# A change to a kernel

A Trainium2 kernel in raw Bass. Each change is traced through the code before it is run; then its result is given, and at the end why.

## The inputs

The reference program's inputs, by name, type and shape:

~~~text
x: float32 [1250, 768]
src: int32 [41250]
dst: int32 [41250]
L0_gnn_W_fc: float32 [64, 64]
L0_gnn_attn_l: float32 [12, 64]
L0_gnn_attn_r: float32 [12, 64]
L0_gnn_W_res: float32 [64, 64]
L0_mix_w_qkv: float32 [768, 2304]
L0_mix_w_proj: float32 [768, 768]
L0_mix_b_proj: float32 [768]
L0_ffn_Wg: float32 [3, 768]
L0_ffn_W1: float32 [3, 768, 384]
L0_ffn_b1: float32 [3, 384]
L0_ffn_W2: float32 [3, 384, 768]
L0_ffn_b2: float32 [3, 768]
L1_gnn_W: float32 [768, 768]
L1_gnn_b: float32 [768]
L1_mix_W_qkv: float32 [768, 2304]
L1_mix_b_qkv: float32 [2304]
L1_mix_W_proj: float32 [768, 768]
L1_mix_b_proj: float32 [768]
L1_ffn_ln1_g: float32 [768]
L1_ffn_ln1_b: float32 [768]
L1_ffn_qkv_w: float32 [768, 2304]
L1_ffn_qkv_b: float32 [2304]
L1_ffn_proj_w: float32 [768, 768]
L1_ffn_proj_b: float32 [768]
L1_ffn_ln2_g: float32 [768]
L1_ffn_ln2_b: float32 [768]
L1_ffn_gate_w: float32 [768, 8]
L1_ffn_w1: float32 [8, 768, 384]
L1_ffn_b1: float32 [8, 384]
L1_ffn_w2: float32 [8, 384, 768]
L1_ffn_b2: float32 [8, 768]
~~~

## The kernel

This version passes the check below. Parts that the changes do not touch are left out, as marked.

~~~python
from contextlib import ExitStack
import concourse.bass as bass
from concourse import mybir
F32 = mybir.dt.float32
F16 = mybir.dt.float16
F32R = mybir.dt.float32r
BF16 = mybir.dt.bfloat16
I32 = mybir.dt.int32
ALU = mybir.AluOpType
ACT = mybir.ActivationFunctionType
AX_X = mybir.AxisListType.X
P = 128
N = 1250
D = 768
KT = D // P
TT = 125
NT = N // TT
H = 12
E = 41250
# ... lines 20 to 23 left out
BIG = 3.0e38
# ... lines 25 to 48 left out
def stage_adjacency(nc, g, src, dst):
    g.new_stage()
    with ExitStack() as c:
# ... lines 52 to 64 left out
        before = g.sb(c, "before", [NT, NT], F32)
# ... lines 66 to 69 left out
        SLOTS = 2
# ... lines 71 to 82 left out
        used = g.sem("adj_onehots_used")
# ... lines 84 to 91 left out
        with nc.Block() as block:
# ... lines 93 to 99 left out
            def _(pool):
# ... lines 101 to 111 left out
                with pool.Fori(0, NT) as b:
                    pool.wait_ge(staged_s, b + 1)
                    pool.sem_inc(mask_turn, 1)
                    pool.tensor_scalar(no_edge_row, staged[:, :], 0.5, -BIG, ALU.is_lt, ALU.mult).then_inc(masked_s, 1)
                    pool.wait_ge(masked_s, b + 2)
                    pool.tensor_copy(g.no_edge[:, bass.ds(b, 1)].squeeze(1), no_edge_row).then_inc(mask_kept, 1)
                    pool.wait_ge(mask_kept, b + 1)
            @block.vector
            def _(dve):
# ... lines 121 to 138 left out
                dve.scalar_tensor_tensor(out=touches[:, :], in0=range_rows[:, 1], scalar=block_lo[:, 0:1],
                                         in1=touches[:, :], op0=ALU.is_ge, op1=ALU.mult).then_inc(vec, 1)
                dve.wait_ge(vec, 9)
                dve.tensor_tensor(range_rows[:, :, :], tile_idf[:, :, :], wide(touches[:, :], 2), ALU.mult).then_inc(vec, 1)
# ... lines 143 to 145 left out
                dve.tensor_scalar(first_last[:, 2:3], first_last[:, 1:2], -1.0, float(ES), ALU.mult, ALU.add).then_inc(cnt, 1)
# ... lines 147 to 160 left out
                dve.sem_inc(used, SLOTS)
                with dve.Fori(0, NT) as b:
# ... lines 163 to 165 left out
                    with dve.Fori(lo, hi) as i:
                        t = nc.s_assert_within(dve.snap(i + shift), 0, ES - 1)
                        slot = dve.snap(i % SLOTS)
                        dve.wait_ge(used, i + 1)
# ... lines 170 to 190 left out
            def _(pe):
# ... lines 192 to 205 left out
                with pe.Fori(0, NT) as b:
# ... lines 207 to 212 left out
                    with pe.Fori(lo, hi) as i:
# ... lines 214 to 220 left out
                        op.then_inc(used, 1)
# ... lines 222 to 262 left out
def stage_store(nc, g, out, add=None):
# ... lines 264 to 302 left out
def stage_norm(nc, g, name, src, dst, gamma=None, beta=None, acc=None):
    g.new_stage()
    with ExitStack() as c:
# ... lines 306 to 322 left out
        with nc.Block() as block:
            if gamma is not None:
# ... lines 325 to 329 left out
            def _(pe):
# ... lines 331 to 335 left out
                for n, (c0, w) in enumerate(CHUNKS):
                    total(n, lambda k: src[:, k, c0:c0 + w], n, summed)
# ... lines 338 to 341 left out
            def _(act):
                def to_mean(n):
# ... lines 344 to 347 left out
                    act.activation(mean[:, n % 2, 0:w], ps[n][:, 0:w], ACT.Copy, scale=1.0 / D).then_inc(meaned, 1)
                def to_square(n):
# ... lines 350 to 353 left out
                    act.activation(square[:, n % 2, :, 0:w], dst[:, :, c0:c0 + w], ACT.Square).then_inc(squared, 1)
                def to_std(n):
# ... lines 356 to 359 left out
                    act.activation(std[:, n % 2, 0:w], ps[3 + n][:, 0:w], ACT.Sqrt, bias=g.eps5[:, 0:1],
                                   scale=1.0 / D).then_inc(rooted, 1)
# ... lines 362 to 369 left out
                if gamma is not None:
                    act.wait_ge(gb_loaded, 32)
                    act.wait_ge(scaled, n_ch)
                    for k in range(KT):
                        act.activation(dst[:, k, :], dst[:, k, :], ACT.Identity, bias=gb[:, 1, k:k + 1], scale=gb[:, 0, k:k + 1])
            @block.vector
            def _(dve):
                if acc is not None:
                    dve.tensor_tensor(acc[:, :, :], acc[:, :, :], src[:, :, :], ALU.add).then_inc(acc_added, 1)
                    dve.wait_ge(acc_added, 1)
                for n, (c0, w) in enumerate(CHUNKS):
                    dve.wait_ge(meaned, n + 1)
                    dve.tensor_tensor(dst[:, :, c0:c0 + w], src[:, :, c0:c0 + w], wide(mean[:, n % 2, 0:w], KT),
                                      ALU.subtract).then_inc(centred, 1)
                for n, (c0, w) in enumerate(CHUNKS):
# ... lines 385 to 390 left out
                    dve.tensor_tensor(dst[:, :, c0:c0 + w], dst[:, :, c0:c0 + w], wide(rstd[:, n % 2, 0:w], KT),
                                      ALU.mult).then_inc(scaled, 1)
def stage_gat_project(nc, g, W):
    g.new_stage()
    with ExitStack() as c:
# ... lines 396 to 415 left out
        with nc.Block() as block:
# ... lines 417 to 421 left out
            def _(sp):
                sp.wait_ge(cleared, 2)
                for n, w in enumerate((W["L0_gnn_W_fc"], W["L0_gnn_W_res"])):
                    for h in range(2):
                        sp.dma_start(w_rows[64 * h:64 * h + 64, n, 64 * h:64 * h + 64], w).then_inc(loaded, 16)
                for n, a in enumerate((W["L0_gnn_attn_l"], W["L0_gnn_attn_r"])):
                    sp.dma_start(attn_rows[:, n], a.rearrange("(p h) e -> p (h e)", h=2)).then_inc(loaded, 16)
                sp.dma_start(g.counts_dram, g.counts_T[:, :, :]).then_inc(spilled, 16)
# ... lines 430 to 434 left out
            def _(pe):
# ... lines 436 to 445 left out
                for t in range(NT):
                    if t >= 3:
                        pe.wait_ge(ft_kept, t - 2)
                    for k in range(KT):
                        op = pe.matmul(ps[2 * (t % 3) + k // 3][0:TT, (k % 3) * (P + 4):(k % 3 + 1) * (P + 4)],
                                       g.y_T[:, k, t * TT:(t + 1) * TT], rhs[:, k], start=True, stop=True)
                    op.then_inc(projected, 1)
                for t in range(NT):
# ... lines 454 to 456 left out
                    pe.transpose(ps[6 + t % 2][0:H, 0:TT], g.a_cols[:, t, 0], g.ident[0:TT, 0:TT]).then_inc(a_turned, 1)
            @block.vector
            def _(dve):
# ... lines 460 to 470 left out
                for t in range(NT):
                    dve.wait_ge(projected, t + 1)
                    for h in range(2):
                        part = ps[2 * (t % 3) + h][0:TT, 0:3 * (P + 4)].rearrange("p (k j) -> p k j", k=3)
                        for n in range(2):
                            op = dve.tensor_copy(g.a_cols[:, t, n, 6 * h:6 * h + 6].rearrange("p (k j) -> p k j", k=3),
# ... lines 477 to 489 left out
def stage_gat_rows(nc, g):
    g.new_stage()
    with ExitStack() as c:
# ... lines 493 to 501 left out
        with nc.Block() as block:
# ... lines 503 to 508 left out
            def _(dve):
                a1, a2 = g.a_cols[:, :, 0], g.a_cols[:, :, 1]
                dve.tensor_tensor(e_sum[:, :, :], a2, g.a1_max[:, :, :], ALU.add).then_inc(chain, 1)
                dve.wait_ge(chain, 1)
                dve.scalar_tensor_tensor(out=e_max[:, :, :], in0=e_sum[:, :, :], scalar=0.2, in1=e_sum[:, :, :],
                                         op0=ALU.mult, op1=ALU.max).then_inc(chain, 1)
                dve.wait_ge(chain, 2)
                dve.tensor_tensor(uv[:, :, 0], a2, e_max[:, :, :], ALU.subtract).then_inc(chain, 1)
                dve.scalar_tensor_tensor(out=uv[:, :, 1], in0=a2, scalar=0.2, in1=e_max[:, :, :],
                                         op0=ALU.mult, op1=ALU.subtract).then_inc(chain, 1)
                dve.tensor_scalar(g.a1_fifth[:, :, :], a1, 0.2, None, ALU.mult).then_inc(chain, 1)
# ... lines 520 to 527 left out
                        pe.wait_ge(row_kept, t - 1)
                    pe.transpose(ps[t % 2][0:2 * H, 0:TT], uv[:, t].rearrange("p n h -> p (n h)"),
                                 g.ident[0:TT, 0:TT]).then_inc(turned, 1)
def stage_gat_attend(nc, g):
# ... lines 532 to 539 stand in the diff
        v_wide = g.sb(c, "v_wide", [TT, 2, N], F32)
        ft_one = g.sb(c, "ft_one", [TT, 2, NT, P], F32)
        ring = g.sb(c, "gat_ring", [TT, SLOTS, N], F32)
        den = g.sb(c, "gat_den", [P, N], F32)
        agg = g.sb(c, "gat_agg", [P, N], F32)
# ... lines 545 to 556 stand in the diff
        inv_s = g.sem("gata_inverted")
        mean_s = g.sem("gata_normed")
        res_s = g.sem("gata_residual")
        res_added = g.sem("gata_residual_added")
# ... lines 561 to 569 left out
        with nc.Block() as block:
            @block.sync
            def _(sp):
                for h in range(2):
                    for wide_t, o in ((u_wide, 0), (v_wide, H)):
                        sp.dma_start(wide_t[:, h], g.uv_dram[h + o:h + o + 1, :].partition_broadcast(TT)).then_inc(uv_loaded[h], 16)
                with sp.Fori(1, KT) as p:
                    for h in range(2):
                        sp.wait_ge(high_s, n2 * p - n2 + NT * (h + 1))
                        for wide_t, o in ((u_wide, 0), (v_wide, H)):
                            sp.dma_start(wide_t[:, h], g.uv_dram[bass.ds(p * 2 + h + o, 1), :].partition_broadcast(TT)).then_inc(uv_loaded[h], 16)
            @block.gpsimd
            def _(pool):
                def wait(sem, value):
                    pool.wait_ge(sem, value)
                    pool.sem_inc(pool_turn, 1)
                def load_ft(p, h):
                    ftp = g.ft[:, :, bass.ds(p, 1), :].squeeze(2)
                    pool.tensor_copy(ft_one[:, h, :, own[h]], ftp[:, :, own[h]]).then_inc(ft_s, 1)
                def body(p, q):
                    for i in range(n2):
                        if i == 0:
                            wait(used, n2 * p + SLOTS)
                            load_ft(p, 1)
# ... lines 594 to 602 stand in the diff
                load_ft(0, 0)
                pairs(pool, body)
            @block.scalar
            def _(act):
                act.sem_inc(taken, 2)
                def lower(p, i):
                    h, j = i // NT, i % NT
# ... lines 610 to 616 stand in the diff
                    for n, (c0, w) in enumerate(CHUNKS):
                        act.activation(den[own[h], c0:c0 + w], ps[3 * h + n][other[h], 0:w], ACT.Copy)
                        op = act.activation(agg[own[h], c0:c0 + w], ps[3 * h + n][own[h], 0:w], ACT.Copy)
                    op.then_inc(taken, 1)
# ... lines 621 to 631 stand in the diff
                    take(p, 0)
                pairs(act, body)
                take(KT - 1, 1)
            @block.vector
            def _(dve):
                dve.sem_inc(used, SLOTS)
# ... lines 638 to 645 left out
                def norm(q):
                    dve.wait_ge(inv_s, 3 * q + 3)
                    dve.tensor_tensor(agg[:, :], agg[:, :], den[:, :], ALU.mult).then_inc(mean_s, 1)
# ... lines 649 to 653 left out
                def add(q):
                    dve.wait_ge(res_added, 3 * q + 4)
                    xq = g.x_T[:, bass.ds(q, 1), :].squeeze(1)
                    dve.scalar_tensor_tensor(out=xq, in0=agg[:, :], scalar=0.0, in1=xq, op0=ALU.max, op1=ALU.add).then_inc(added, 1)
                def body(p, q):
# ... lines 659 to 678 stand in the diff
                            if i == 11:
                                norm(q)
                            if i in (12, 14, 17):
                                add_residual(q, {12: 0, 14: 1, 17: 2}[i])
# ... lines 683 to 692 left out
            def _(pe):
                def residual(q, n):
                    c0, w = CHUNKS[n]
                    pe.wait_ge(res_added, 3 * q + (2 if n == 2 else 1))
                    pe.matmul(ps[6 + n % 2][:, 0:w], g.w_res[:, :], g.y_T[:, bass.ds(q, 1), c0:c0 + w].squeeze(1),
                              start=True, stop=True).then_inc(res_s, 1)
                def body(p, q):
                    for i in range(n2):
                        h, j = i // NT, i % NT
# ... lines 702 to 711 stand in the diff
                        op.then_inc(used, 1)
                        if q is not None and i in (2, 12):
                            for n in ((0, 1) if i == 2 else (2,)):
# ... lines 715 to 719 left out
def project_T(pe, banks, w, src):
    for k in range(KT):
        for n, (c0, wd) in enumerate(CHUNKS):
            op = pe.matmul(banks[n][:, 0:wd], w[:, k], src[:, k, c0:c0 + wd], start=(k == 0), stop=(k == KT - 1))
    return op
def stage_mix0(nc, g, w_qkv, src, o_T, spare):
    g.new_stage()
    with ExitStack() as c:
# ... lines 728 to 768 left out
        n2 = 2 * NT
        with nc.Block() as block:
            @block.sync
            def _(sp):
                with sp.Fori(0, KT) as p:
                    sp.wait_ge(w_used, p + 1)
                    for n in range(3):
                        sp.dma_start(w[:, :, n], w_qkv.rearrange("(k f) (n m) -> f k n m", f=P, n=3)[:, :, n, bass.ds(p * P, P)]).then_inc(loaded, 16)
                    for h in range(2):
                        sp.wait_ge(maxed, n2 * p + 1)
                        sp.dma_start(a1_wide[:, h], g.a1_dram[bass.ds(2 * p + h, 1), :].partition_broadcast(TT)).then_inc(wide_s[h], 16)
# ... lines 780 to 786 left out
            def _(pe):
                pe.wait_ge(ones_s, 1)
                with pe.Fori(0, KT) as p:
                    pe.wait_ge(loaded, 48 * p + 48)
                    pe.wait_ge(taken, 3 * p + 1)
                    project_T(pe, ps[0:3], w[:, :, 0], src).then_inc(projected, 1)
                    for t in range(NT):
                        for kk in range(KT):
                            op = pe.matmul(ps[3 + t // 2][0:TT, (t % 2) * 256:(t % 2) * 256 + 256],
                                           src[:, kk, t * TT:(t + 1) * TT], w[:, kk, 1:3, :],
# ... lines 797 to 823 left out
            def _(dve):
                with dve.Fori(0, KT) as p:
                    def most(k0, k1):
                        for i in range(k0, k1):
# ... lines 828 to 830 left out
                            dve.wait_ge(maxed, n2 * p + i + 1)
                            dve.sem_inc(max_turn, 1)
                            dve.tensor_tensor_reduce(masked[:, :], a1_wide[:, h], g.no_edge[:, b], 1.0, -BIG,
# ... lines 834 to 854 left out
                    for n in range(2):
                        dve.tensor_tensor(kv[:, n], ps[3][:, n * P:(n + 1) * P], g.pair_mask[:, :], ALU.mult).then_inc(kv_s, 1)
                    most(17, n2)
                    dve.wait_ge(maxed, n2 * p + n2 + 1)
                    dve.tensor_copy(g.a1_max[:, :, bass.ds(2 * p, 2)], pair_max[:, :, :]).then_inc(max_kept, 1)
# ... lines 860 to 862 left out
                    for n, (c0, wd) in enumerate(CHUNKS):
                        dve.wait_ge(inv_s, 3 * p + n + 1)
                        op = dve.tensor_tensor(o_T[:, bass.ds(p, 1), c0:c0 + wd].squeeze(1), q_low[:, c0:c0 + wd], inv[:, c0:c0 + wd], ALU.mult)
                    op.then_inc(done, 1)
# ... lines 867 to 873 stand in the diff
        bias_sb = g.sb(c, f"{name}_bias", [P, mt], F32)
        bias_x = g.sb(c, f"{name}_bias_x", [P, mt], F32)
        t_sb = g.sb(c, f"{name}_t", [P, N], F32) if add_to is not None else None
        loaded = [g.sem(f"{name}_w_loaded{i}") for i in range(2)]
        bias_loaded = g.sem(f"{name}_bias_loaded")
        bias_s = g.sem(f"{name}_bias_scaled")
        summed = g.sem(f"{name}_summed")
# ... lines 881 to 886 stand in the diff
            def _(sp):
                if expert is None:
                    w_of, b_of = w, bias
                else:
                    e = sp.value_load(expert, min_val=0, max_val=w.shape[0] - 1)
                    w_of = w[bass.ds(e, 1)].squeeze(0)
                    b_of = bias[bass.ds(e, 1)].squeeze(0)
# ... lines 894 to 896 left out
                for m in range(1, mt):
# ... lines 898 to 900 left out
                if refill is not None:
                    sp.dma_start(*refill).then_inc(refilled, 16)
                    sp.wait_ge(refilled, 16)
            @block.tensor
            def _(pe):
                for m in range(mt):
# ... lines 907 to 909 left out
                    for k in range(kt):
                        for n, (c0, wd) in enumerate(CHUNKS):
                            op = pe.matmul(ps[3 * (m % 2) + n][:, 0:wd], w_sb[:, m % 2, k], src[:, k, c0:c0 + wd],
                                           start=(k == 0), stop=(k == kt - 1))
                    op.then_inc(summed, 1)
            @block.scalar
            def _(act):
                act.wait_ge(bias_loaded, 16)
                act.activation(bias_x[:, :], bias_sb[:, :], ACT.Copy, scale=scale).then_inc(bias_s, 1)
                act.wait_ge(bias_s, 1)
                for m in range(mt):
                    act.wait_ge(summed, m + 1)
                    if add_to is not None and m >= 1:
                        act.wait_ge(added, m)
                    for n, (c0, wd) in enumerate(CHUNKS):
# ... lines 925 to 930 stand in the diff
                    for m in range(mt):
                        dve.wait_ge(taken, m + 1)
                        if times is None:
                            op = dve.tensor_tensor(add_to[:, m], add_to[:, m], t_sb[:, :], ALU.add)
                        else:
# ... lines 936 to 941 stand in the diff
    with ExitStack() as c:
        wg = g.sb(c, "choose_wg", [P, KT, NE], F32)
        mean = g.sb(c, "choose_mean", [P, KT], F32)
        mean_wide = g.sb(c, "choose_mean_wide", [P, KT, P], F32)
# ... lines 946 to 950 left out
        exp_s = g.sem("choose_exp")
# ... lines 952 to 955 left out
        with nc.Block() as block:
# ... lines 957 to 961 left out
            def _(dve):
# ... lines 963 to 967 left out
                step(dve.tensor_reduce(mean[:, :], src[:, :, :], AX_X, ALU.add))
                dve.tensor_scalar(mean_wide[:, :, :], mean[:, :].unsqueeze(2).broadcast_to([P, KT, P]), 1.0 / N, None,
                                  ALU.mult).then_inc(mean_s, 1)
                dve.wait_ge(logits, 1)
                dve.tensor_reduce(s[:, top], ps[0][:, 0:NE], AX_X, ALU.max, negate=True).then_inc(top_s, 1)
                dve.wait_ge(exp_s, 1)
                step(dve.reciprocal(s[:, inv], s[:, total]))
                step(dve.tensor_scalar(s[:, prob], s[:, exps], s[:, inv], None, ALU.mult))
# ... lines 976 to 979 left out
                step(dve.scalar_tensor_tensor(out=s[:, nof], in0=s[:, is2], scalar=2.0, in1=s[:, is1], op0=ALU.mult, op1=ALU.max))
                dve.tensor_copy(expert, s[:, nof])
            @block.scalar
            def _(act):
                act.wait_ge(top_s, 1)
                act.activation(s[:, exps], ps[0][:, 0:NE], ACT.Exp, bias=s[:, top], accum_out=s[:, total]).then_inc(exp_s, 1)
# ... lines 986 to 992 left out
def stage_gcn(nc, g, w_gcn, bias, src, x_T):
    g.new_stage()
    HALF = D // 2
    with ExitStack() as c:
# ... lines 997 to 1016 left out
        with nc.Block() as block:
            @block.sync
            def _(sp):
                for i in range(2):
                    sp.dma_start(w[:, i], w_gcn.rearrange("(k f) m -> f k m", f=P)[:, :, i * HALF:(i + 1) * HALF]).then_inc(loaded, 16)
                sp.dma_start(bias_sb[:, :], bias.rearrange("(m f) -> f m", f=P), allow_slow_non_contiguous=True).then_inc(loaded, 16)
            @block.tensor
            def _(pe):
                pe.wait_ge(looped, NT)
                for n, (c0, wd) in enumerate(CHUNKS):
                    for j in range(NT):
                        op = pe.matmul(ps[n][:, 0:wd], g.ones[0:TT, :], g.counts_T[:, j, c0:c0 + wd], start=(j == 0), stop=(j == NT - 1))
# ... lines 1029 to 1034 left out
                for i in range(2 * NT):
# ... lines 1036 to 1038 left out
                    for k in range(KT):
                        op = pe.matmul(ps[4 + i % 4][0:TT, 0:HALF], src[:, k, t * TT:(t + 1) * TT], w[:, i // NT, k],
# ... lines 1041 to 1043 left out
                for m in range(KT):
                    if m >= 2:
                        pe.wait_ge(scaled, m - 1)
                    for j in range(NT):
                        for n, (c0, wd) in enumerate(CHUNKS):
                            op = pe.matmul(ps[3 * (m % 2) + n][:, 0:wd], h[:, j, m * P:(m + 1) * P], g.counts_T[:, j, c0:c0 + wd],
# ... lines 1050 to 1052 left out
            def _(act):
# ... lines 1054 to 1057 left out
                for i in range(2 * NT):
                    t, half = i % NT, i // NT
                    act.wait_ge(projected, i + 1)
                    act.activation(h[:, t, half * HALF:(half + 1) * HALF], ps[4 + i % 4][0:TT, 0:HALF], ACT.Copy,
                                   scale=norm_cols[:, t:t + 1]).then_inc(h_s, 1)
            @block.vector
            def _(dve):
                for j in range(NT):
                    own = g.counts_T[:, j, j * TT:(j + 1) * TT]
# ... lines 1067 to 1074 left out
                for m in range(KT):
# ... lines 1076 to 1078 left out
                    for n, (c0, wd) in enumerate(CHUNKS):
                        op = dve.tensor_tensor(t_sb[:, m % 2, c0:c0 + wd], ps[3 * (m % 2) + n][:, 0:wd], norm[:, c0:c0 + wd], ALU.mult)
# ... lines 1081 to 1084 left out
def stage_mix1(nc, g, w_qkv, b_qkv, src, o_T):
    g.new_stage()
    EPS = 1e-6
    with ExitStack() as c:
# ... lines 1089 to 1137 left out
        with nc.Block() as block:
            @block.vector
            def _(dve):
                def keep_kv(p, b):
# ... lines 1142 to 1147 left out
                    dve.tensor_tensor(v_two[:, bass.ds(slot, 1), 2 * b:2 * b + 2].squeeze(1), kvb[:, :, 1], wide(bias_kv[:, 1], 2),
# ... lines 1149 to 1241 left out
            def _(sp):
                def load(sem, p, parts):
                    for n in parts:
                        sp.dma_start(w[:, :, n], w_qkv.rearrange("(k f) (n m) -> f k n m", f=P, n=3)[:, :, n, bass.ds(p * P, P)]).then_inc(sem, 16)
                def load_bias(p):
                    for n in range(2):
                        sp.dma_start(bias_kv[:, n], b_qkv.rearrange("(n m) -> n m", n=3)[n + 1:n + 2, bass.ds(p * P, P)].partition_broadcast(TT)).then_inc(kv_bias_loaded, 16)
# ... lines 1249 to 1264 left out
            def _(pe):
                def project_q(p):
                    pe.wait_ge(wq_loaded, 16 * p + 16)
                    project_T(pe, ps[0:3], w[:, :, 0], src).then_inc(q_projected, 1)
# ... lines 1269 to 1335 left out
            def _(act):
# ... lines 1337 to 1341 left out
                def body(p, more):
# ... lines 1343 to 1350 left out
                    for i, (c0, wd) in enumerate(CHUNKS):
                        act.wait_ge(pe_s, 15 * p + PE_OF[f"cons{i}"])
                        act.activation(alloc[:, c0:c0 + wd], ps[RING[i]][:, 0:wd], ACT.Sigmoid, bias=eps[:, 0:1]).then_inc(act_s, 1)
# ... lines 1354 to 1359 left out
def stage_attention(nc, g, w_qkv, b_qkv, src, o_T):
# ... lines 1361 to 1365 left out
    with ExitStack() as c:
# ... lines 1367 to 1407 left out
        with nc.Block() as block:
            @block.sync
            def _(sp):
                sp.dma_start(bias_qk[:, :, :], b_qkv[0:2 * D].rearrange("(n m f) -> f n m", f=P, n=2), allow_slow_non_contiguous=True).then_inc(bias_loaded, 16)
                with sp.Fori(0, KT) as p:
                    sp.wait_ge(w_used, p + 1)
                    for n in range(3):
                        sp.dma_start(w[:, :, n], w_qkv.rearrange("(k f) (n m) -> f k n m", f=P, n=3)[:, :, n, bass.ds(p * P, P)]).then_inc(loaded, 16)
                    sp.wait_ge(v_s, 3 * p + 1)
                    sp.dma_start(bias_v[:, :, :].rearrange("p h e -> p (h e)"),
                                 b_qkv.rearrange("(n m) -> n m", n=3)[2:3, bass.ds(p * P, P)].partition_broadcast(TT)).then_inc(v_bias_loaded, 16)
# ... lines 1419 to 1438 left out
            def _(pe):
                pe.wait_ge(filled, 9)
                with pe.Fori(0, KT) as p:
                    pe.wait_ge(loaded, 48 * p + 48)
                    pe.wait_ge(exped, CH * p + NC)
                    project_T(pe, ps[3:6], w[:, :, 0], src).then_inc(projected, 1)
                    pe.wait_ge(taken, 2 * p + 1)
                    project_T(pe, ps[0:3], w[:, :, 1], src).then_inc(projected, 1)
# ... lines 1447 to 1490 left out
                    AHEAD = 4
# ... lines 1492 to 1516 left out
            def _(act):
# ... lines 1518 to 1520 left out
                with act.Fori(0, KT) as p:
                    for i, (to, b0) in enumerate(((q_a, 3), (k_a, 0))):
                        act.wait_ge(projected, 5 * p + i + 1)
                        for n, (c0, wd) in enumerate(CHUNKS):
                            for h in range(2):
                                op = act.activation(to[own[h], h, c0:c0 + wd], ps[b0 + n][own[h], 0:wd], ACT.Identity,
                                                    bias=bias_qk[own[h], i, bass.ds(p, 1)])
# ... lines 1528 to 1534 left out
                    for i in range(STEPS):
                        act.wait_ge(summed, STEPS * p + i + 1)
                        for n, (c0, wd) in enumerate(CHUNKS):
                            act.wait_ge(scored, CH * p + NC * i + n + 1)
                            act.activation(prob[:, i % 2, c0:c0 + wd], ps[3 + n][0:TT, 0:wd], ACT.Exp, scale=0.125).then_inc(exped, 1)
# ... lines 1540 to 1543 left out
            def _(dve):
# ... lines 1545 to 1550 left out
                with dve.Fori(0, KT) as p:
# ... lines 1552 to 1576 left out
                    def shift(h):
# ... lines 1578 to 1580 left out
                        dve.tensor_tensor(q_b[shift_rows[h], h].rearrange("p (t n) -> p t n", n=TT), wide(ps[6][0:NT, 0:TT], NT),
                                          block_mask[:, :, :], ALU.mult).then_inc(shifts, 1)
                    def finish(h):
# ... lines 1584 to 1586 left out
                        dve.tensor_tensor(o_T[own[h], bass.ds(p, 1), :].squeeze(1), raw[own[h], h], inv[own[h], :], ALU.mult).then_inc(done, 1)
# ... lines 1588 to 1600 left out
def stage_gates(nc, g, gate_w, b2, src, z_T, y_high, y_low):
    g.new_stage()
    NE = 8
    with ExitStack() as c:
# ... lines 1605 to 1609 left out
        lower = g.sb(c, "gates_lower", [TT, NE, NE], F32)
# ... lines 1611 to 1627 left out
        high_s = g.sem("gates_y_high")
        ps = g.psum
        with nc.Block() as block:
# ... lines 1631 to 1638 left out
            def _(pool):
                pool.memset(lower[:, :, :], 1.0).then_inc(lower_s, 1)
# ... lines 1641 to 1664 left out
            def _(act):
                for k in range(KT):
                    act.activation(y_high[:, k], src[:, k], ACT.Copy).then_inc(high_s, 1)
# ... lines 1668 to 1670 left out
            def _(dve):
# ... lines 1672 to 1676 left out
                for k in range(KT):
                    dve.wait_ge(high_s, k + 1)
# ... lines 1679 to 1688 left out
                step(dve.tensor_tensor(equal[:, :, :, :], equal[:, :, :, :], lower[:, :, :].unsqueeze(1).broadcast_to([TT, NT, NE, NE]), ALU.mult))
# ... lines 1690 to 1692 left out
                step(dve.scalar_tensor_tensor(out=diff[:, :, :], in0=rank[:, :, :], scalar=2.0, in1=diff[:, :, :], op0=ALU.is_lt, op1=ALU.mult))
                step(dve.tensor_reduce(top[:, :, 1:2], diff[:, :, :], AX_X, ALU.add))
                step(dve.reciprocal(top[:, :, 2:3], top[:, :, 1:2]))
                dve.tensor_tensor(gate[:, :, :], diff[:, :, :], top[:, :, 2:3].broadcast_to([TT, NT, NE]), ALU.mult).then_inc(gated, 1)
# ... lines 1697 to 1704 left out
def stage_experts(nc, g, w1, b1, w2, y_high, y_low, spare, acc):
    g.new_stage()
    NE, HT = 8, 3
    with ExitStack() as c:
# ... lines 1709 to 1738 left out
        with nc.Block() as block:
            @block.sync
            def _(sp):
# ... lines 1742 to 1745 left out
                with sp.Fori(1, NE) as e:
                    sp.wait_ge(w1_low, e)
                    sp.dma_start(w1_raw, w1_v[:, bass.ds(e, 1)].squeeze(1)).then_inc(w1_loaded, 16)
                    sp.wait_ge(w2_low, e)
                    sp.dma_start(w2_raw, w2_v[:, bass.ds(e, 1)].squeeze(1)).then_inc(w2_loaded, 16)
                    sp.wait_ge(gated, HT * e)
                    sp.dma_start(gate, g.gates_dram[bass.ds(e, 1), :].partition_broadcast(P)).then_inc(gate_loaded, 16)
# ... lines 1753 to 1766 left out
            def _(pe):
                def products(banks, hl, k_tiles, cols, right, chunks, sem):
# ... lines 1769 to 1775 left out
                    if sem is not None:
# ... lines 1777 to 1779 left out
                def second(e):
# ... lines 1781 to 1783 left out
                    for m in range(KT):
# ... lines 1785 to 1787 left out
                        if DOWN_BANKS[m] is not Z:
# ... lines 1789 to 1814 left out
            def _(act):
                def high_of(hl, raw, loaded, e, last_used, sem):
                    act.wait_ge(loaded, 16 * e + 16)
                    if last_used is not None:
                        act.wait_ge(*last_used)
                    act.activation(hl[:, 0], raw, ACT.Copy).then_inc(sem, 1)
                def gelu(e, m):
                    act.wait_ge(up, HT * e + m + 1)
                    act.wait_ge(hid_low, HT * e + m + 1)
                    for n, (c0, wd) in enumerate(CHUNKS):
                        op = act.activation(hid[:, m, c0:c0 + wd], ps[UP_BANKS[m][n]][:, 0:wd], ACT.Gelu,
                                            bias=b1_sb[:, bass.ds(e, 1), m:m + 1].squeeze(1))
# ... lines 1827 to 1848 left out
            def _(dve):
# ... lines 1850 to 1852 left out
                def body(e):
                    dve.wait_ge(gate_loaded, 16 * e + 16)
                    for m in range(HT):
                        dve.wait_ge(made, HT * e + m + 1)
                        dve.tensor_tensor(hid[:, m], hid[:, m], gate, ALU.mult).then_inc(gated, 1)
# ... lines 1858 to 1869 left out
class Ground:
    def __init__(self, nc, ctx):
# ... lines 1872 to 1878 left out
        self.no_edge = None
    def sb(self, ctx, name, shape, dt):
        return ctx.enter_context(self.nc.sbuf_tensor(name, shape, dt))
    def sem(self, name):
        s = self.nc.alloc_semaphore(name)
        self.stage_sems.append(s)
        return s
# ... lines 1886 to 1892 left out
def program(nc, x, src, dst, W, out, until=None):
    with ExitStack() as ctx:
# ... lines 1895 to 1897 left out
        g.y_T = g.sb(ctx, "y_T", [P, KT, N], F32)
        counts_memory, gat_memory, no_edge_memory = (ctx.enter_context(ExitStack()) for _ in range(3))
        counts = g.sb(counts_memory, "counts_T", [P, NT, N], F32)
        g.counts_T = counts[0:TT]
        g.ft = g.sb(gat_memory, "ft", [TT, NT, KT, P], F32)
        g.a_cols = g.sb(gat_memory, "a_cols", [TT, NT, 2, H], F32)
        g.a1_fifth = g.sb(gat_memory, "a1_fifth", [TT, NT, H], F32)
# ... lines 1905 to 1910 stand in the diff
        stage_norm(nc, g, "ln0", g.x_T, g.y_T)
        if until == "ln0":
            g.x_T = g.y_T
            return stage_store(nc, g, out)
        g.a1_dram = nc.dram_tensor("a1_rows_dram", (H, N), F32).ap()
        g.uv_dram = nc.dram_tensor("uv_rows_dram", (2 * H, N), F32).ap()
        stage_gat_project(nc, g, W)
        with ExitStack() as c:
# ... lines 1919 to 1925 stand in the diff
        gat_memory.close()
        if until in ('gat', 'mix0'):
            return stage_store(nc, g, out)
        stage_norm(nc, g, "ln1", g.x_T, g.y_T)
        with ExitStack() as c:
            weight = g.sb(c, "ffn0_weight", [P, 1], F32)
# ... lines 1932 to 1938 stand in the diff
            return stage_store(nc, g, out)
        stage_norm(nc, g, "ln2", g.x_T, g.y_T)
        stage_gcn(nc, g, W["L1_gnn_W"], W["L1_gnn_b"], g.y_T, g.x_T)
        if until == "gcn":
            return stage_store(nc, g, out)
        counts_memory.close()
        with ExitStack() as c:
            o_T = g.sb(c, "o_T1", [P, KT, N], F32)
            stage_mix1(nc, g, W["L1_mix_W_qkv"], W["L1_mix_b_qkv"], g.y_T, o_T)
            stage_linear(nc, g, "mix1_proj", W["L1_mix_W_proj"], W["L1_mix_b_proj"], o_T, KT, KT, ACT.Sigmoid, add_to=g.x_T, scale=2.0)
        if until == "mix1":
            return stage_store(nc, g, out)
        z_T = g.y_T
        stage_norm(nc, g, "ln3", g.x_T, z_T)
        with ExitStack() as c:
            o_T = g.sb(c, "o_T2", [P, KT, N], F32)
            with ExitStack() as c2:
                zn_T = g.sb(c2, "zn_T", [P, KT, N], F32)
                stage_norm(nc, g, "ln4", z_T, zn_T, W["L1_ffn_ln1_g"], W["L1_ffn_ln1_b"])
                stage_attention(nc, g, W["L1_ffn_qkv_w"], W["L1_ffn_qkv_b"], zn_T, o_T)
            stage_linear(nc, g, "att_proj", W["L1_ffn_proj_w"], W["L1_ffn_proj_b"], o_T, KT, KT, ACT.Identity, add_to=z_T)
        stage_norm(nc, g, "ln5", z_T, z_T, W["L1_ffn_ln2_g"], W["L1_ffn_ln2_b"], acc=g.x_T)
# ... lines 1961 to 1963 left out
        stage_gates(nc, g, W["L1_ffn_gate_w"], W["L1_ffn_b2"], g.y_T, g.x_T, y_high, y_low)
        stage_experts(nc, g, W["L1_ffn_w1"], W["L1_ffn_b1"], W["L1_ffn_w2"], y_high, y_low,
                      g.y_T[:, :, :].rearrange("p k n -> p (k n)"), g.x_T)
        stage_store(nc, g, out)
_INS = ['x', 'src', 'dst', 'L0_gnn_W_fc', 'L0_gnn_attn_l', 'L0_gnn_attn_r', 'L0_gnn_W_res', 'L0_mix_w_qkv', 'L0_mix_w_proj', 'L0_mix_b_proj', 'L0_ffn_Wg', 'L0_ffn_W1', 'L0_ffn_b1', 'L0_ffn_W2', 'L0_ffn_b2', 'L1_gnn_W', 'L1_gnn_b', 'L1_mix_W_qkv', 'L1_mix_b_qkv', 'L1_mix_W_proj', 'L1_mix_b_proj', 'L1_ffn_ln1_g', 'L1_ffn_ln1_b', 'L1_ffn_qkv_w', 'L1_ffn_qkv_b', 'L1_ffn_proj_w', 'L1_ffn_proj_b', 'L1_ffn_ln2_g', 'L1_ffn_ln2_b', 'L1_ffn_gate_w', 'L1_ffn_w1', 'L1_ffn_b1', 'L1_ffn_w2', 'L1_ffn_b2']
def kernel(**inputs):
# ... lines 1970 to 1974 left out
    arrays, W = {}, {}
    for name in _INS:
        a = _np.ascontiguousarray(inputs[name])
        arrays[f"in_{name}_dram"] = a
        W[name] = nc.dram_tensor(f"in_{name}_dram", a.shape, _mybir.dt.from_np(a.dtype), kind="ExternalInput").ap()
    out = nc.dram_tensor("out_0_dram", (N, D), F32, kind="ExternalOutput").ap()
    program(nc, W["x"], W["src"], W["dst"], W, out)
    r = _run(nc, [arrays], core_ids=[0])
    return r.results[0]["out_0_dram"]
~~~

## The check

Each version is built for the chip and then run in the instruction-level simulator with its race detector on. The run must end, and the outputs must be finite and agree with the reference within bounds. A version can fail by a data race, a semaphore race, a deadlock, NaN or inf, wrong values, a read of memory that it has not written, or a refusal by the build. The simulator fills memory that was never written with NaN and refuses most reads of bytes that still belong to an earlier tile. The race detector takes semaphore waits and drains, with what follows from them, as order. Queue order serves between TensorE's matmuls and transposes, except in the row-tile case below; on another engine it does not order a compute instruction's write after an earlier compute instruction's read, whatever the distance. It also counts as data races, when nothing orders them, two engines on one PSUM bank and 32-partition quadrant, reads included; two matmuls from different row tiles of one tiling mode into one bank and quadrant; and two Pool instructions in which different Q7 cores both read or both write the same 16 partitions, the cores being counted from each operand's start partition. A wait on an engine's compute instruction covers its earlier compute instructions. Most reads of SBUF or PSUM bytes last written under another tensor's name are refused, padding included.

## Change 1, to the kernel above

~~~diff
--- before.py
+++ after.py
@@ -532,8 +532,10 @@
     g.new_stage()
     SLOTS = 5
     n2 = 2 * NT
-    WEIGHED_BY_DVE = [i for i in range(n2) if i % 5 in (0, 2)]
-    WEIGHED_BY_POOL = [i for i in range(n2) if i not in WEIGHED_BY_DVE]
+    BY_DVE = [i for i in range(n2) if i % 10 in (0, 5)]
+    BY_POOL = [i for i in range(n2) if i not in BY_DVE]
+    LOW_BY_DVE = [i for i in range(n2) if i % 10 in (2, 7)]
+    LOW_BY_ACT = [i for i in range(n2) if i not in LOW_BY_DVE]
     assert n2 % SLOTS == 0
     with ExitStack() as c:
         u_wide = g.sb(c, "u_wide", [TT, 2, N], F32)
@@ -545,12 +547,11 @@
         ones_s = g.sem("gata_ones")
         uv_loaded = [g.sem(f"gata_uv{i}") for i in range(2)]
         ft_s = g.sem("gata_ft")
-        low_s = g.sem("gata_low")
-        raised = g.sem("gata_raised")
+        low_act, low_dve = g.sem("gata_low_by_act"), g.sem("gata_low_by_dve")
         high_s = g.sem("gata_high")
         exp_s = g.sem("gata_exp")
-        prob_pool = g.sem("gata_prob_by_pool")
-        prob_dve = g.sem("gata_prob_by_dve")
+        log_pool = g.sem("gata_log_by_pool")
+        log_dve = g.sem("gata_log_by_dve")
         used = g.sem("gata_used")
         taken = g.sem("gata_taken")
         clamped = g.sem("gata_clamped")
@@ -594,9 +595,9 @@
                         if i == NT + 5:
                             wait(used, n2 * p + NT + SLOTS)
                             load_ft(nc.gpsimd.snap((p + 1) % KT) if q is not None else 1, 0)
-                        if i in WEIGHED_BY_POOL:
-                            wait(exp_s, n2 * p + i + 1)
-                            pool.tensor_tensor(ring[:, i % SLOTS], ring[:, i % SLOTS], g.counts_T[:, i % NT], ALU.mult).then_inc(prob_pool, 1)
+                        if i in BY_POOL:
+                            wait(high_s, n2 * p + i + 1)
+                            pool.tensor_tensor(ring[:, i % SLOTS], ring[:, i % SLOTS], g.counts_T[:, i % NT], ALU.add).then_inc(log_pool, 1)
                 pool.memset(ft_one[:, 0, :, other[0]], 1.0).then_inc(ones_s, 1)
                 pool.wait_ge(ones_s, 1)
                 pool.memset(ft_one[:, 1, :, other[1]], 1.0).then_inc(ones_s, 1)
@@ -610,7 +611,7 @@
                     act.wait_ge(uv_loaded[h], 32 * p + 32)
                     act.wait_ge(used, n2 * p + i + 1)
                     act.activation(ring[:, i % SLOTS], v_wide[:, h], ACT.Identity,
-                                   bias=g.a1_fifth[:, j, bass.ds(2 * p + h, 1)]).then_inc(low_s, 1)
+                                   bias=g.a1_fifth[:, j, bass.ds(2 * p + h, 1)]).then_inc(low_act, 1)
                 def take(p, h):
                     act.wait_ge(used, n2 * p + NT * (h + 1) + SLOTS)
                     act.wait_ge(added, p + 1)
@@ -621,11 +622,15 @@
                 def body(p, q):
                     AHEAD = 2
                     for i in range(AHEAD):
-                        lower(p, i)
+                        if i in LOW_BY_ACT:
+                            lower(p, i)
                     for i in range(n2):
-                        act.wait_ge(high_s, n2 * p + i + 1)
+                        if i in BY_DVE:
+                            act.wait_ge(log_dve, len(BY_DVE) * p + BY_DVE.index(i) + 1)
+                        else:
+                            act.wait_ge(log_pool, len(BY_POOL) * p + BY_POOL.index(i) + 1)
                         act.activation(ring[:, i % SLOTS], ring[:, i % SLOTS], ACT.Exp).then_inc(exp_s, 1)
-                        if i + AHEAD < n2:
+                        if i + AHEAD in LOW_BY_ACT:
                             lower(p, i + AHEAD)
                         if i == 3 and q is not None:
                             take(q, 1)
@@ -659,20 +664,19 @@
                     for i in range(n2):
                         h, j = i // NT, i % NT
                         dve.wait_ge(uv_loaded[h], 32 * p + 32)
-                        dve.wait_ge(low_s, n2 * p + i + 1)
-                        op = dve.scalar_tensor_tensor(out=ring[:, i % SLOTS], in0=u_wide[:, h],
-                                                      scalar=g.a_cols[:, j, 0, bass.ds(2 * p + h, 1)],
-                                                      in1=ring[:, i % SLOTS], op0=ALU.add, op1=ALU.max)
-                        if i in WEIGHED_BY_DVE:
-                            op.then_inc(high_s, 1)
+                        if i in LOW_BY_DVE:
+                            dve.wait_ge(used, n2 * p + i + 1)
+                            dve.tensor_scalar(ring[:, i % SLOTS], v_wide[:, h], g.a1_fifth[:, j, bass.ds(2 * p + h, 1)], None,
+                                              ALU.add).then_inc(low_dve, 1)
+                            dve.wait_ge(low_dve, len(LOW_BY_DVE) * p + LOW_BY_DVE.index(i) + 1)
                         else:
-                            op.then_inc(raised, 1)
-                            dve.wait_ge(raised, len(WEIGHED_BY_POOL) * p + WEIGHED_BY_POOL.index(i) + 1)
-                            dve.tensor_scalar(ring[:, i % SLOTS], ring[:, i % SLOTS], 0.0, None, ALU.min).then_inc(high_s, 1)
-                        if i - 2 in WEIGHED_BY_DVE:
-                            dve.wait_ge(exp_s, n2 * p + i - 1)
-                            dve.scalar_tensor_tensor(out=ring[:, (i - 2) % SLOTS], in0=ring[:, (i - 2) % SLOTS], scalar=1.0,
-                                                     in1=g.counts_T[:, (i - 2) % NT], op0=ALU.min, op1=ALU.mult).then_inc(prob_dve, 1)
+                            dve.wait_ge(low_act, len(LOW_BY_ACT) * p + LOW_BY_ACT.index(i) + 1)
+                        dve.scalar_tensor_tensor(out=ring[:, i % SLOTS], in0=u_wide[:, h],
+                                                 scalar=g.a_cols[:, j, 0, bass.ds(2 * p + h, 1)],
+                                                 in1=ring[:, i % SLOTS], op0=ALU.add, op1=ALU.max).then_inc(high_s, 1)
+                        if i in BY_DVE:
+                            dve.wait_ge(high_s, n2 * p + i + 1)
+                            dve.tensor_tensor(ring[:, i % SLOTS], ring[:, i % SLOTS], g.counts_T[:, j], ALU.add).then_inc(log_dve, 1)
                         if q is not None:
                             if i in (5, 7, 9):
                                 invert(q, (i - 5) // 2)
@@ -702,10 +706,7 @@
                         if j == 0:
                             pe.wait_ge(taken, 2 * p + h + 1)
                             pe.wait_ge(ft_s, 2 * p + h + 1)
-                        if i in WEIGHED_BY_DVE:
-                            pe.wait_ge(prob_dve, len(WEIGHED_BY_DVE) * p + WEIGHED_BY_DVE.index(i) + 1)
-                        else:
-                            pe.wait_ge(prob_pool, len(WEIGHED_BY_POOL) * p + WEIGHED_BY_POOL.index(i) + 1)
+                        pe.wait_ge(exp_s, n2 * p + i + 1)
                         for n, (c0, w) in enumerate(CHUNKS):
                             op = pe.matmul(ps[3 * h + n][:, 0:w], ft_one[:, h, j], ring[:, i % SLOTS, c0:c0 + w],
                                            start=(j == 0), stop=(j == NT - 1))
@@ -867,7 +868,8 @@
                     dve.wait_ge(max_kept, p + 1)
                     dve.wait_ge(done, p + 1)
                     dve.sem_inc(max_turn, 1)
-def stage_linear(nc, g, name, w, bias, src, kt, mt, func, dst=None, add_to=None, scale=1.0, times=None, expert=None, refill=None):
+def stage_linear(nc, g, name, w, bias, src, kt, mt, func, dst=None, add_to=None, scale=1.0, times=None, expert=None, refill=None,
+                 logs=None):
     g.new_stage()
     with ExitStack() as c:
         w_sb = g.sb(c, f"{name}_w", [P, 2, kt, P], F32)
@@ -881,6 +883,7 @@
         taken = g.sem(f"{name}_taken")
         added = g.sem(f"{name}_added")
         refilled = g.sem(f"{name}_refilled")
+        raised, logged, signed, joined = (g.sem(f"{name}_{x}") for x in ("raised", "logged", "signed", "joined"))
         ps = g.psum
         with nc.Block() as block:
             @block.sync
@@ -925,6 +928,10 @@
                         out = dst[:, m, c0:c0 + wd] if add_to is None else t_sb[:, c0:c0 + wd]
                         op = act.activation(out, ps[3 * (m % 2) + n][:, 0:wd], func, bias=bias_x[:, m:m + 1], scale=scale)
                     op.then_inc(taken, 1)
+                    if logs is not None and m >= 1:
+                        for j in (2 * m - 2, 2 * m - 1):
+                            act.wait_ge(raised, j + 1)
+                            act.activation(logs[:, j % 5], logs[:, j % 5], ACT.Ln).then_inc(logged, 1)
             if add_to is not None:
                 @block.vector
                 def _(dve):
@@ -936,6 +943,21 @@
                             op = dve.scalar_tensor_tensor(out=add_to[:, m], in0=t_sb[:, :], scalar=times,
                                                           in1=add_to[:, m], op0=ALU.mult, op1=ALU.add)
                         op.then_inc(added, 1)
+                        if logs is None or m == 0:
+                            continue
+                        counts = refill[0]
+                        for j in (2 * m - 2, 2 * m - 1):
+                            dve.wait_ge(refilled, 16)
+                            if j >= 5:
+                                dve.wait_ge(joined, j - 4)
+                            dve.tensor_scalar(logs[:, j % 5], counts[:, j], 0.5, None, ALU.max).then_inc(raised, 1)
+                        for j in (2 * m - 2, 2 * m - 1):
+                            dve.wait_ge(raised, j + 1)
+                            dve.tensor_scalar(counts[:, j], counts[:, j], -0.5, BIG / (2 * E), ALU.add, ALU.mult).then_inc(signed, 1)
+                        for j in (2 * m - 2, 2 * m - 1):
+                            dve.wait_ge(logged, j + 1)
+                            dve.wait_ge(signed, j + 1)
+                            dve.tensor_tensor(counts[:, j], counts[:, j], logs[:, j % 5], ALU.min).then_inc(joined, 1)
 def stage_choose(nc, g, w_gate, src, weight, expert):
     g.new_stage()
     NE = 3
@@ -1905,6 +1927,7 @@
         g.w_res = g.sb(gat_memory, "w_res", [P, P], F32)
         g.a1_max = g.sb(gat_memory, "a1_max", [TT, NT, H], F32)
         g.no_edge = g.sb(no_edge_memory, "no_edge", [TT, NT, N], BF16)
+        no_edge_flat = g.no_edge[:, :, :].rearrange("p j n -> p (j n)")
         g.counts_dram = nc.dram_tensor("counts_dram", (TT, NT * N), F32).ap().rearrange("p (j n) -> p j n", j=NT)
         stage_adjacency(nc, g, src, dst)
         stage_load(nc, g, x)
@@ -1919,7 +1942,7 @@
             o_T = g.sb(c, "o_T", [P, KT, N], F32)
             stage_mix0(nc, g, W["L0_mix_w_qkv"], g.y_T, o_T, counts[:, :, :].rearrange("p j n -> p (j n)"))
             stage_linear(nc, g, "mix0_proj", W["L0_mix_w_proj"], W["L0_mix_b_proj"], o_T, KT, KT, ACT.Identity, add_to=g.x_T,
-                         refill=(g.counts_T[:, :, :], g.counts_dram))
+                         refill=(g.counts_T, g.counts_dram), logs=no_edge_flat[:, 0:5 * 2 * N].bitcast(F32).rearrange("p (j n) -> p j n", j=5))
         no_edge_memory.close()
         stage_gat_rows(nc, g)
         stage_gat_attend(nc, g)
@@ -1932,7 +1955,8 @@
             expert = g.sb(c, "ffn0_expert", [P, 1], I32)
             hid_T = g.sb(c, "ffn0_hid_T", [P, 3, N], F32)
             stage_choose(nc, g, W["L0_ffn_Wg"], g.y_T, weight[:, :], expert[:, :])
-            stage_linear(nc, g, "ffn0_up", W["L0_ffn_W1"], W["L0_ffn_b1"], g.y_T, KT, 3, ACT.Gelu, dst=hid_T, expert=expert[0:1, 0:1])
+            stage_linear(nc, g, "ffn0_up", W["L0_ffn_W1"], W["L0_ffn_b1"], g.y_T, KT, 3, ACT.Gelu, dst=hid_T, expert=expert[0:1, 0:1],
+                         refill=(g.counts_T, g.counts_dram))
             stage_linear(nc, g, "ffn0_down", W["L0_ffn_W2"], W["L0_ffn_b2"], hid_T, 3, KT, ACT.Identity, add_to=g.x_T,
                          times=weight[:, 0:1], expert=expert[0:1, 0:1])
         if until == "ffn0":
~~~

### Trace

1. Diff, in order.
- attend lists: `BY_DVE` = {0,5,10,15}, `BY_POOL` the other 16, `LOW_BY_DVE` = {2,7,12,17}, `LOW_BY_ACT` the other 16.
- semaphores: `low_act`, `low_dve`, `log_pool`, `log_dve` replace four others.
- Pool: adds `counts_T` to a ring slot after `high_s`.
- ACT: lowers only its list, and Exp waits on a log semaphore.
- DVE: four lowers from `v_wide`, max into the ring, four adds of counts.
- PE: waits `exp_s`.
- stage_linear: `logs`, four semaphores, Ln on ACT, three DVE loops rewriting counts.
- program: `no_edge_flat` bitcast as logs (5 slots), refill in mix0_proj and again in ffn0_up.

2. Values of the rewritten counts. `tensor_scalar(counts, -0.5, BIG / (2 * E), add, mult)`: the factor is 3e38/82500 = 3.64e33. Count 0 gives -1.8e33, and the min with ln 0.5 keeps -1.8e33. Count 1 gives min(1.8e33, ln 1) = 0, and count 3 gives ln 3. The largest conceivable count, 41250, gives 1.5e38, below fp32 max. Ln sees at least 0.5. All finite.

3. Does dropping `min 0` and `min 1.0` let Exp overflow? On an edge the score minus the masked maximum is at most rounding above 0, so Exp gives about the count. On a non-edge, a modest positive score plus -1.8e33 gives Exp 0. A destination with no in-edge is different: its a1_max is -3e38, e_max is -6e37, uv is +6e37, and 6e37 - 1.8e33 would give inf. E = 41250 = 33 · 1250, an average in-degree of 33, so an empty destination is not expected for spread-out edges. The edge data are not in the code; this remains a small residue.

4. Buffer of logs. `no_edge` is [125,10,1250] BF16, 12500 elements a partition. The slice `0:5 * 2 * N` is all 12500, which is 6250 F32 = 5·1250. The `max` op writes a full slot before Ln reads it. The last no_edge readers are in mix0, a separate earlier block, and `no_edge_memory.close()` follows mix0_proj. F32 SBUF operands are legal for DVE and ACT. Bytes written and read go through the same view.

5. Does mix0_proj deadlock? DVE at m=1 waits `refilled` 16, while SP issues the refill only after its loop to m=5. With ACT stopped in m=1 at `wait_ge(raised, 1)`, `taken` is already 2. The two-bank rotation needs taken 1 for PE m=2 and taken 2 for m=3, so summed reaches 4. SP's load of m=5 reuses slot 1, last read by m=3, which needs summed 4. The refill is then issued, DVE continues and ACT resumes. Lines 898-900 and 907-909 are left out; the two-slot reuse needs no more than these values.

6. Hazards in the counts loops. For m=1, j=0,1: raised reaches 2; the in-place sign op waits `raised` j+1, so its write follows the earlier read of counts[j]; the min waits `logged` j+1 and `signed` j+1. The Trainium skill's Vector page says a same-engine read-after-write needs a semaphore, and each pair here has one. For m=3, j=5 reuses slot 0 and waits joined 1, given in m=1. For m=5, j=8 waits joined 4 and j=9 waits joined 5; m=4 ends with joined 8. ACT at m=5 handles j=8,9, so all ten tiles are done. A joined wait also covers ACT's Ln, which DVE awaited.

7. Ring slots. `used` starts at 5, so a wait for n2·p+i+1 means matmul i-5 is finished. DVE at i=2, p=1 waits 23, meaning 18 matmuls done, index 17 of pass 0. i=7 waits for matmul 2 and i=17 for matmul 12. The write into slot i%5 therefore follows PE's read, and through PE's `exp_s` wait every ACT, Pool and DVE access of the previous user. Nothing is left unordered here.

8. One slot's chain. i=1: ACT lower → `low_act`; DVE max → `high_s`; Pool waits 20p+2, adds, log_pool 1; ACT waits 16p+1; Exp; PE waits `exp_s` 20p+2. i=5: DVE max, `wait_ge(high_s, 20p+6)`, add, log_dve 2; ACT waits 4p+2. i=2: DVE lower, wait low_dve 4p+1, max. i=19: low_act index 15, so 16p+16. ACT lowers in rising order, its `i + AHEAD in LOW_BY_ACT` ending at 19. Each semaphore has one incrementing engine, and totals per pass are 16, 4, 16, 4 and 20.

9. Cycles in attend. ACT lowers i+2 after Exp i and waits for matmul i-3, whose Exp was issued earlier. Pool at i=0 waits for all of pass p-1, which needs earlier Exps; at i=15 it waits for matmuls 0 to 9, whose adds Pool has issued. `take(q, 1)` comes after `lower(p, 5)`, so DVE can finish i=5 before its inverse needs the take. At i=12 PE increments `used` before residual 2, which needs add_residual 0 at DVE i=12; DVE's lower at 12 needs only matmul 7. DVE i=17 needs matmul 12, issued before that residual. No loop closes.

10. Does SP overwrite `v_wide` under a reader? SP waits `high_s` 20p-20+10(h+1). DVE's own lowers precede its max on a `low_dve` wait, and ACT's lowers, up to i=9 or 19, precede through `low_act`. Covered. DVE also waits `uv_loaded[h]` 32p+32 before reading.

11. Legality. `tensor_scalar` with pointer `g.a1_fifth[:, j, ds(...)]` is a [125,1] F32 operand starting at partition 0. Pool's add has SBUF operands, all at partition 0, so the same cores touch the same partitions. No bank is added.

12. Who needs raw counts afterwards? stage_gcn does. ffn0_up now refills from `counts_dram`, with SP waiting 16 inside its block, after attend and before gcn; counts_memory closes after gcn. The denominators use the same ring values, so the ratio is unchanged.

13. Weighing. The riskiest access is the refill awaited at m=1 while SP still loads weights; `taken` 2 letting PE reach summed 4 closes it. The ring writes by DVE are closed by `dve.wait_ge(used, ...)`. The residue is step 3's empty destination, unlikely at degree 33. The forecast is a pass.

Verdict before the run: it passes the check (chance of passing: 86 in 100).

### Result

The version passed the check.

## Why change 1 passed

A near version produced NaN or inf:

~~~text
NonfiniteError: counts_T has 53 nonfinite elements, 0.03392%
~~~

From that version to this one:

~~~diff
--- before.py
+++ after.py
@@ -954,5 +954,5 @@
                         for j in (2 * m - 2, 2 * m - 1):
                             dve.wait_ge(raised, j + 1)
-                            dve.tensor_scalar(counts[:, j], counts[:, j], -0.5, BIG, ALU.add, ALU.mult).then_inc(signed, 1)
+                            dve.tensor_scalar(counts[:, j], counts[:, j], -0.5, BIG / (2 * E), ALU.add, ALU.mult).then_inc(signed, 1)
                         for j in (2 * m - 2, 2 * m - 1):
                             dve.wait_ge(logged, j + 1)
~~~

The most exposed step is the sign product, where `counts[:, j]` is turned into a large negative or positive number. The line `dve.tensor_scalar(counts[:, j], counts[:, j], -0.5, BIG / (2 * E), ALU.add, ALU.mult)` keeps it finite. Its factor is 3.0e38 / 82500, about 3.64e33. Count 0 gives about -1.8e33. Even 41250 edges on one pair would give 41249.5 times the factor, about 1.5e38, below the fp32 maximum of about 3.4e38.

The near version differs only in this factor, `BIG`. Count 0 then gives -1.5e38 and count 1 gives 1.5e38, both finite. Count 2 gives 4.5e38, which overflows. The message names `counts_T` with 53 nonfinite elements, 0.03392%; 53 of 125 · 1250 = 156250 is that percentage, so one tile was reported. The likely elements are its pairs with two or more edges.

The later `ALU.min` with the logarithm would replace +inf by a finite value, but the check already fails on nonfinite values on the way. What that version would give on a chip is not run. The deciding rule is fp32 range, with the constants from the code and the nonfinite refusal from the message.

The trace in hindsight. The forecast was right. Step 2 decided it: it takes the factor 3.64e33 and bounds the largest count, 41250, at 1.5e38, which rules out the overflow that the near version meets from count 2 on.

Step 9 has one false phrase: "matmuls 0 to 9, whose adds Pool has issued". Of tiles 0 to 9, `BY_DVE` holds 0 and 5, so Pool issued eight of those ten adds and DVE two; the absence of a cycle does not depend on it.

Step 3 says that on an edge Exp gives about the count; it gives the count times the exponential of a score that is at most about 0, so at most about the count, and the finiteness it argues for still follows.

Step 5 rests partly on left-out waits, and says so. Step 3's empty destination rests on edge data that are not in the code; the pass shows no such failure on the test data, and an input with an empty destination is not run. The pass also settles the `refilled` wait at m=1 for the simulator.

To carry over. When a mask is built by multiplying counts by a huge constant, evaluate the product at the largest possible count, not only at 0 and 1, because this check refuses an intermediate inf even where a later `ALU.min` would remove it.
